# Transformer block of quantised cross-attention, rotary self-attention and routed feed-forward

A Trainium2 kernel in raw Bass, and a series of changes to it. Each change is traced through the code, then its result is given.

The kernel normalises `x_all` for the queries, quantises queries, keys and values, runs cross-attention over 8,192 context rows, then a self-attention stage and an expert feed-forward stage on the residual kept in `x_all`. The cross-attention loop walks 512 units, each one head and 128 queries: the tensor engine writes five score chunks per unit into two alternating PSUM slots, and the vector engine scales them into `score` while taking the row minimum. The scalar engine then writes `n_op` as bytes in four quarters, a transposing DMA from the sync queue turns each quarter into `pairs`, GPSIMD unpacks it into `nT`, and the tensor engine accumulates the value product in `pO`. Per head, `pO` is copied, its four groups are folded by matmuls, and the result is multiplied by the reciprocal denominators into `att_g`. Each engine runs its own instruction stream, and counting semaphores such as `s_m`, `s_mu`, `s_eu`, `s_n`, `s_un` and `s_av` order every hand-over.

## The inputs

The reference program's inputs, by name, type and shape:

~~~text
x: float32 [64, 64, 256]
ctx_2048: float32 [64, 128, 256]
L0_xattn_Wq: float32 [256, 256]
L0_xattn_bq: float32 [256]
L0_xattn_Wkv: float32 [256, 512]
L0_xattn_bkv: float32 [512]
L0_xattn_Wp: float32 [256, 256]
L0_xattn_bp: float32 [256]
L0_attn_Wq: float32 [256, 256]
L0_attn_Wk: float32 [256, 64]
L0_attn_Wv: float32 [256, 64]
L0_attn_Wout: float32 [256, 256]
L0_ffn_gate_w: float32 [8, 256]
L0_ffn_shared_wg: float32 [352, 256]
L0_ffn_shared_wu: float32 [352, 256]
L0_ffn_shared_wd: float32 [256, 352]
L0_ffn_exp_wg: float32 [8, 176, 256]
L0_ffn_exp_wu: float32 [8, 176, 256]
L0_ffn_exp_wd: float32 [8, 256, 176]
~~~

## The kernel

This version passes the check below. Parts that the changes do not touch are left out, as marked.

~~~python
from contextlib import ExitStack
import numpy as np
import concourse.bass as bass
from concourse import mybir
F32 = mybir.dt.float32
BF16 = mybir.dt.bfloat16
U16 = mybir.dt.uint16
U8 = mybir.dt.uint8
F16 = mybir.dt.float16
ACT = mybir.ActivationFunctionType
ALU = mybir.AluOpType
AX = mybir.AxisListType
P = 128
D = 256
DC = D // P
H = 16
HD = D // H
BANK = 512
ROUND = 12582912.0
LN255 = float(np.log(255.0))
EPS_STEP = 1e-8
LN_EPS = 1e-5
def build(nc, a, out):
    NT = a["x"].shape[0] * a["x"].shape[1]
    NK = a["ctx_T"].shape[1]
    QT, KT = NT // P, NK // P
    UNITS = H * QT
    CH = 2 * BANK
    NCH = NK // CH
    PARTS = 3
    KR = PARTS * HD
    CG = 4
    TG = 4
    NG = QT // TG
    x_t = a["x"].rearrange("b t d -> (b t) d").rearrange("(n p) d -> p n d", p=P)
    out_t = out.rearrange("b t d -> (b t) d").rearrange("(n p) d -> p n d", p=P)
    kT_d = nc.dram_tensor("keys_transposed", [H * KR, NK], BF16, kind="Internal").ap()
    qT_d = nc.dram_tensor("queries_transposed", [D, NT], BF16, kind="Internal").ap()
    v_d = nc.dram_tensor("value_integers", [H, P, KT * HD], F16, kind="Internal").ap()
    att_d = nc.dram_tensor("attention_outputs", [NG, P, TG, D], F32, kind="Internal").ap()
    top = ExitStack()
    with top:
        def sb(name, shape, dt, ctx=top):
            return ctx.enter_context(nc.sbuf_tensor(name, shape, dt))
        def ps(name, shape, dt, ctx):
            per_bank = BANK * 4 // mybir.dt.size(dt)
            used = int(np.prod(shape[1:]))
            whole = ctx.enter_context(nc.psum_tensor(name, [P, -(-used // per_bank) * per_bank], dt))
# ... lines 49 to 51 left out
        def sem(name, ctx=top):
            return ctx.enter_context(nc.semaphore(name))
# ... lines 54 to 77 left out
            def _(sp):
                sp.dma_start(x_all[:], x_t).then_inc(s_x, 16)
                for dst, src in ((wkv_sb, a["L0_xattn_Wkv"]), (wq_sb, a["L0_xattn_Wq"]), (wp_sb, a["L0_xattn_Wp"])):
                    sp.dma_start(dst[:], src.rearrange("(c p) n -> p c n", p=P)).then_inc(s_w, 16)
                sp.dma_start(bq_sb[:], a["L0_xattn_bq"].rearrange("(a n) -> a n", a=1)).then_inc(s_w, 16)
                sp.wait_ge(s_zero, 4)
                for r in range(PARTS):
                    sp.dma_start(bkv_sb[32 * r:32 * r + 1, :],
                                 a["L0_xattn_bkv"].rearrange("(a n) -> a n", a=1)).then_inc(s_w, 16)
                sp.wait_ge(s_w, 7 * 16)
                sp.wait_ge(s_x, 16)
            @block.gpsimd
            def _(pool):
                nc.gpsimd.memset(ident[:], 0.0).then_inc(s_zero, 1)
                nc.gpsimd.memset(ident_h[:], 0.0).then_inc(s_zero, 1)
                nc.gpsimd.memset(ones[:], 1.0)
                nc.gpsimd.memset(eps[:], LN_EPS).then_inc(s_zero, 1)
                nc.gpsimd.memset(bkv_sb[:], 0.0).then_inc(s_zero, 1)
                pool.wait_ge(s_zero, 4)
                for m in (ident, ident_h):
                    nc.gpsimd.affine_select(out=m[:], in_=m[:], compare_op=ALU.not_equal, fill=1.0, base=0,
                                            pattern=[[-1, P]], channel_multiplier=1).then_inc(s_id, 1)
                pool.wait_ge(s_id, 2)
        def layer_norm(which):
            with ExitStack() as ln:
# ... lines 103 to 105 left out
                with nc.Block() as block:
                    @block.vector
                    def _(dve):
                        for t in range(QT):
                            last = nc.vector.bn_stats(stats[:, t, :], x_all[:, t, :])
                        last.then_inc(s_st, 1)
                        dve.wait_ge(s_st, 1)
                        for t in range(QT):
                            last = nc.vector.bn_aggr(mean_var[:, t, :], stats[:, t, :])
                        last.then_inc(s_st, 1)
                        dve.wait_ge(s_sd, 1)
                        nc.vector.reciprocal(rstd[:], std[:])
                    @block.scalar
                    def _(act):
                        act.wait_ge(s_st, 2)
                        nc.scalar.activation(std[:], mean_var[:, :, 1], ACT.Sqrt, bias=eps[:]).then_inc(s_sd, 1)
        layer_norm("query")
        G = 2
        NI = KT // G
# ... lines 125 to 137 left out
        KC = H * KR // P
# ... lines 139 to 151 left out
        START = 2
        def after(it):
            return it + START + 1
# ... lines 155 to 158 left out
        with nc.Block() as block:
            cT_d = a["ctx_T"].rearrange("(c p) n -> p c n", p=P)
            @block.sync
            def _(sp):
                def load(it, i):
                    sp.dma_start(cT[i][:], cT_d[:, :, bass.ds(it * G * P, G * P)]).then_inc(s_c[i], 16)
                load(0, 0)
                load(1, 1)
                with sp.Fori(0, NI // 2 - 1) as k:
                    for i in range(2):
                        it = k * 2 + i
                        sp.wait_ge(s_kv, after(it))
                        load(it + 2, i)
            @block.gpsimd
            def _(pool):
                with pool.Fori(0, NI // 2) as k:
                    for i in range(2):
                        it = k * 2 + i
                        pool.wait_ge(s_kts, after(it))
                        pool.dma_start(kT_d.rearrange("(c p) n -> p c n", p=P)[:, :, bass.ds(it * G * P, G * P)],
                                       kT_s[i][:].rearrange("p c n g -> p c (n g)")).then_inc(s_kst[i], 16)
                for i in range(2):
                    pool.wait_ge(s_kst[i], 16 * (NI // 2))
# ... lines 182 to 241 left out
            def _(dve):
                dve.sem_inc(s_kp, START)
                Q = 32
# ... lines 245 to 256 left out
                def quantise(it, i):
                    LINKS = 9
# ... lines 259 to 281 left out
        NI_Q = QT // G
# ... lines 283 to 305 left out
        with nc.Block() as block:
            @block.gpsimd
            def _(pool):
                for it in range(NI_Q):
                    if it > 0:
                        pool.wait_ge(s_xt, it + 1)
                    for g in range(G):
                        t = it * G + g
                        last = nc.gpsimd.tensor_scalar(xn[:, g, :], x_all[:, t, :], mean_var[:, t, 0:1],
                                                       rstd[:, t:t + 1], ALU.subtract, ALU.mult)
                        last.then_inc(s_xn, 1)
            @block.tensor
            def _(pe):
# ... lines 319 to 371 left out
            def _(dve):
                dve.sem_inc(s_qi, 1)
                with dve.Fori(0, NI_Q) as it:
                    LINKS = 5
                    done = [0]
                    def link(ins):
                        done[0] += 1
                        ins.then_inc(s_qch, 1)
                        dve.wait_ge(s_qch, it * LINKS + done[0])
                    dve.wait_ge(s_qc, it + 2)
                    link(nc.vector.tensor_reduce(q_amax[:], heads(q_f[:]), AX.X, ALU.max, apply_absolute_value=True))
                    link(nc.vector.tensor_scalar(q_st[:], q_amax[:], 1.0 / 127.0, EPS_STEP, ALU.mult, ALU.max))
                    link(nc.vector.tensor_scalar(q_step[:, 0:UNITS].rearrange("p (h t) -> p t h", h=H)
                                                 [:, bass.ds(it * G, G), :], q_st[:], -1.0, None, ALU.mult))
                    link(nc.vector.reciprocal(q_rst[:], q_st[:]))
                    link(nc.vector.tensor_tensor(heads(q_a[:]), heads(q_f[:]), spread(q_rst[:]), ALU.mult))
                    dve.wait_ge(s_qtp, it + 1)
                    nc.vector.tensor_scalar(q_int[:], q_a[:], ROUND, ROUND, ALU.add, ALU.subtract).then_inc(s_qi, 1)
            @block.sync
            def _(sp):
                with sp.Fori(0, NI_Q) as it:
                    sp.wait_ge(s_qts, it + 2)
                    sp.dma_start(qT_d.rearrange("(c p) n -> p c n", p=P)[:, :, bass.ds(it * G * P, G * P)],
                                 qT_s[:].rearrange("p c g n -> p c (g n)")).then_inc(s_qst, 16)
                sp.wait_ge(s_qst, 16 * NI_Q)
# ... lines 397 to 413 left out
        VB = 8
        with nc.Block() as block:
            @block.gpsimd
            def _(pool):
                for i in range(2):
                    nc.gpsimd.memset(k_op[i].bitcast(F32), 0.0)
            @block.vector
            def _(dve):
                nc.vector.tensor_reduce(v_amax[:], v_f[:].rearrange("p t c -> p c t"), AX.X, ALU.max,
                                        apply_absolute_value=True).then_inc(s_v, 1)
                dve.wait_ge(s_vp, 1)
                nc.vector.tensor_reduce(v_col[:], pV[:], AX.X, ALU.max).then_inc(s_v, 1)
                dve.wait_ge(s_v, 2)
                nc.vector.tensor_scalar(v_step[:], v_col[:], 1.0 / 127.0, EPS_STEP, ALU.mult,
                                        ALU.max).then_inc(s_v, 1)
                dve.wait_ge(s_v, 3)
                for c in range(DC):
                    nc.vector.tensor_scalar(v_diag[:, c, :], ident[:], v_step[:, c:c + 1], None,
                                            ALU.mult).then_inc(s_v, 1)
                    nc.vector.tensor_scalar(wps_sb[:, c, :], wp_sb[:, c, :], v_step[:, c:c + 1], None, ALU.mult)
                dve.wait_ge(s_vp, 2)
                nc.vector.reciprocal(v_rst[:], pVB[:]).then_inc(s_v, 1)
                dve.wait_ge(s_v, 6)
                for b in range(KT // VB):
                    part = v_f[:, b * VB:(b + 1) * VB, :]
                    nc.vector.tensor_tensor(part, part, v_rst[:].unsqueeze(1).to_broadcast([P, VB, D]),
                                            ALU.mult).then_inc(s_vi, 1)
                    dve.wait_ge(s_vi, b + 1)
                    nc.vector.tensor_scalar(v_int[:, :, b * VB:(b + 1) * VB, :].rearrange("p h k d -> p k h d"),
# ... lines 443 to 445 left out
            def _(sp):
                sp.wait_ge(s_vr, KT // VB)
                sp.dma_start(v_d.rearrange("h p n -> p h n"), v_int[:].rearrange("p h k d -> p h (k d)")
                             ).then_inc(s_vd, 16)
                sp.wait_ge(s_vd, 16)
            @block.tensor
            def _(pe):
                pe.wait_ge(s_v, 1)
                for c in range(DC):
                    mm = nc.tensor.transpose(pV[:, c, :], v_amax[:, c * P:(c + 1) * P], ident[:])
                mm.then_inc(s_vp, 1)
                pe.wait_ge(s_v, 5)
                for c in range(DC):
                    mm = nc.tensor.matmul(pVB[:, c * P:(c + 1) * P], ones[:], v_diag[:, c, :], start=True, stop=True)
                mm.then_inc(s_vp, 1)
        vs.close()
        pre.close()
        WIDTH = ((4, 3, 4, 3, 2), (3, 4, 3, 4, 2))
        NM = len(WIDTH[0])
        RING = 2
        NE = 4
        EW = NK // NE
        EK = KT // NE
        EP = EK // 2
        PAIRS = KT // 2
        HEADS = NG * H
        PE_STEPS = "M2 M3 AV M4 N0 N1 FOLD".split()
        DVE_STEPS = "D0 BIAS FIN DEN D1 INV D2 D3 D4".split()
        ACT_STEPS = "E0 E1 E2 OC E3".split()
        assert NM % RING == 1 and all(sum(w) * BANK == NK for w in WIDTH)
        xs = ExitStack()
        q_op = [sb(f"q_op{i}", [P, TG * P], BF16, xs) for i in range(2)]
        v_st = [sb(f"v_st{i}", [P, KT * HD], F16, xs) for i in range(2)]
        v_op = [sb(f"v_op{i}", [P, KT, 32], F16, xs) for i in range(2)]
        step = [sb(f"step{i}", [P, TG], F32, xs) for i in range(2)]
        score = [sb(f"scores{i}", [P, NK], F32, xs) for i in range(2)]
        n_op = [sb(f"n_op{i}", [P, NK], U8, xs) for i in range(2)]
        pairs = [sb(f"pairs{i}", [P, PAIRS, P], U16, xs) for i in range(2)]
        nT = [sb(f"nT{i}", [P, KT, P], F16, xs) for i in range(2)]
        m_part = [sb(f"m_part{i}", [P, NM], F32, xs) for i in range(2)]
        m_rest = [sb(f"m_rest{i}", [P, NM], F32, xs) for i in range(2)]
        bias = [sb(f"bias{i}", [P, 1], F32, xs) for i in range(2)]
        e_sum = [sb(f"e_sum{i}", [P, TG, NE], F32, xs) for i in range(2)]
        den = sb("den", [P, TG], F32, xs)
        rden = sb("rden", [P, TG], F32, xs)
        oT = sb("oT", [P, TG, P], F32, xs)
        fold = sb("fold", [P, HD], F32, xs)
        att_g = sb("att_g", [P, TG, D], F32, xs)
        ring = [ps(f"ring{i}", [P, (4 - i) * BANK], F32, xs) for i in range(RING)]
        pO = ps("pO", [P, TG, P], F32, xs)
        s_k = [sem(f"head_keys_loaded{i}", xs) for i in range(2)]
        s_qh = [sem(f"head_queries_loaded{i}", xs) for i in range(2)]
        s_v = [sem(f"head_values_loaded{i}", xs) for i in range(2)]
        s_init = sem("values_padded", xs)
# ... lines 500 to 505 left out
        s_b = sem("bias_ready", xs)
        s_eu = sem("exp_done", xs)
        s_n = [[sem(f"turned{p}{j}", xs) for j in range(NE)] for p in range(2)]
        s_un = sem("integers_unpacked", xs)
        s_av = sem("value_product_done", xs)
        s_oc = sem("head_products_copied", xs)
        s_of = sem("head_products_folded", xs)
# ... lines 513 to 518 left out
        def scored(u, j):
            return u * NM + j + 1
        def exped(u, j):
            return u * NE + j + 1
        def ge(e, s, value):
            if not isinstance(value, int) or value > 0:
                e.wait_ge(s, value)
        def slot(u, j):
            return ring[(u * NM + j) % RING]
        def span(par, j):
            at = sum(WIDTH[par][:j]) * BANK
            return at, WIDTH[par][j]
        def to_come(hp, t, ahead):
            return (hp, t + ahead) if t + ahead < TG else (1 - hp, t + ahead - TG)
        def exists(u):
            return not isinstance(u, int) or 0 <= u < UNITS
        with nc.Block() as block:
            @block.sync
            def _(sp):
                def turn(u, t):
                    par = t % 2
                    for j in range(NE):
                        sp.wait_ge(s_eu, exped(u, j))
                        sp.sem_inc(s_go, 1)
                        sp.dma_start(pairs[par][:, j * EP:(j + 1) * EP, :],
                                     n_op[par][:, j * EW:(j + 1) * EW].bitcast(U16),
                                     transpose=True).then_inc(s_n[par][j], 16)
                for t in range(TG):
                    turn(t, t)
                with sp.Fori(1, HEADS) as i:
                    for t in range(TG):
                        turn(i * TG + t, t)
            @block.gpsimd
            def _(pool):
                def load_keys(g, h, b):
                    cols = bass.ds(g * TG * P, TG * P)
                    pool.dma_start(k_op[b][0:KR, :], kT_d[h * KR:(h + 1) * KR, :]).then_inc(s_k[b], 16)
                    for r in range(PARTS):
                        pool.dma_start(q_op[b][r * HD:(r + 1) * HD, :], qT_d[h * HD:(h + 1) * HD, cols]
                                       ).then_inc(s_qh[b], 16)
                def load_values(h, b):
# ... lines 560 to 574 left out
                def keys(g, h, i):
                    pool.wait_ge(s_mu, scored((i - 2) * TG + TG - 1, NM - 1))
                    stage_steps(g, h)
                    load_keys(g, h, h % 2)
                def store(g):
                    pool.wait_ge(s_fin, (g + 1) * H)
                    pool.sem_inc(s_turn, 1)
                    pool.dma_start(att_d[bass.ds(g, 1)].rearrange("a p t d -> (a p) t d"), att_g[:]).then_inc(s_as, 16)
                def unpack(u, t, j):
                    par = t % 2
                    pool.wait_ge(s_n[par][j], (u + 2 - par) * 8)
                    if j == 0:
                        ge(pool, s_av, u - 1)
# ... lines 588 to 590 left out
                    nc.gpsimd.tensor_copy(nT[par][:, j * EK:(j + 1) * EK, :].rearrange("p (a c) b -> p a c b", c=2), src
                                          ).then_inc(s_un, 1)
                def head(g, h, i):
                    for t in range(TG):
# ... lines 595 to 621 left out
                for h in range(H):
                    head(0, h, h)
                with pool.Fori(1, NG - 1) as g:
                    for h in range(H):
                        head(g, h, g * H + h)
                for h in range(H):
                    head(NG - 1, h, (NG - 1) * H + h)
                store(NG - 1)
                pool.wait_ge(s_as, 16 * NG)
            @block.tensor
            def _(pe):
                def scores(j, b, t):
                    at, width = span(t % 2, j)
                    for n in range(width):
                        mm = nc.tensor.matmul(slot(t, j)[:, n * BANK:(n + 1) * BANK], q_op[b][:, t * P:(t + 1) * P],
                                              k_op[b][:, at + n * BANK:at + (n + 1) * BANK], start=True, stop=True)
                    mm.then_inc(s_m, 1)
                def value_product(u, i, b, t):
                    pe.wait_ge(s_un, (u + 1) * NE)
                    if t == 0:
                        pe.wait_ge(s_vo, i + 1)
                        ge(pe, s_fin, i)
                    for n in range(KT):
                        mm = nc.tensor.matmul(pO[32 * (n % CG):32 * (n % CG) + 32, t, :], v_op[b][:, n, :],
                                              nT[t % 2][:, n, :], start=n < CG, stop=n >= KT - CG)
                    mm.then_inc(s_av, 1)
                def fold_groups(i):
                    pe.wait_ge(s_oc, i + 1)
                    for t in range(TG):
                        mm = nc.tensor.matmul(pO[:, t, 0:HD], oT[:, t, :], fold[:], start=True, stop=True)
                    mm.then_inc(s_of, 1)
                def period(i, hp, t):
                    u = i * TG + t
                    for x in PE_STEPS:
                        if x[0] in "MN":
                            j, ahead = int(x[1]), 1 if x[0] == "M" else 2
                            if exists(u + ahead):
                                b, to = to_come(hp, t, ahead)
                                if x == "N0" and to == 0:
                                    pe.wait_ge(s_k[b], (i + 2 - b) * 8 + 8)
                                    pe.wait_ge(s_qh[b], (i + 2 - b) * 24 + 24)
                                pe.wait_ge(s_mu, scored(u + ahead, j - RING))
                                scores(j, b, to)
                        elif x == "AV":
                            if exists(u - 2):
                                if t > 1:
                                    value_product(u - 2, i, hp, t - 2)
                                else:
                                    value_product(u - 2, i - 1, 1 - hp, t - 2 + TG)
                        elif t == 1 and exists(i - 1):
                            fold_groups(i - 1)
                pe.wait_ge(s_fold, CG)
                pe.wait_ge(s_k[0], 16)
                pe.wait_ge(s_qh[0], 16 * PARTS)
                for j in range(NM + 2):
                    if j >= RING:
                        pe.wait_ge(s_mu, j + 1 - RING)
                    scores(j % NM, 0, j // NM)
                for hp in range(2):
                    for t in range(TG):
                        period(hp, hp, t)
                with pe.Fori(1, HEADS // 2 - 1) as pair:
                    for hp in range(2):
                        for t in range(TG):
                            period(pair * 2 + hp, hp, t)
                for hp in range(2):
                    for t in range(TG):
                        period(HEADS - 2 + hp, hp, t)
                for t in range(TG - 2, TG):
                    value_product(UNITS - TG + t, HEADS - 1, 1, t)
                fold_groups(HEADS - 1)
            @block.vector
            def _(dve):
                def copy_scores(u, j, b, t):
                    at, width = span(t % 2, j)
                    first, last = at // EW, (at + width * BANK - 1) // EW
                    if j == 0 or first < last or at % EW == 0:
                        ge(dve, s_eu, exped(u - 2, last))
                    dve.wait_ge(s_m, scored(u, j))
                    nc.vector.tensor_scalar(score[t % 2][:, at:at + width * BANK], slot(t, j)[:, 0:width * BANK],
                                            step[b][:, t:t + 1], None, ALU.mult, ALU.min,
                                            accum_out=m_part[t % 2][:, j:j + 1]).then_inc(s_mu, 1)
                def make_bias(u, par):
                    dve.wait_ge(s_mu, scored(u, NM - 1))
                    nc.vector.tensor_scalar(m_rest[par][:], m_part[par][:], LN255, None, ALU.add, ALU.min,
                                            accum_out=bias[par][:]).then_inc(s_b, 1)
                def denominators(i, b):
                    dve.wait_ge(s_eu, exped(i * TG + TG - 1, NE - 1))
                    ge(dve, s_rd, i)
                    nc.vector.tensor_reduce(den[:], e_sum[b][:], AX.X, ALU.add).then_inc(s_den, 1)
                def invert(i):
                    dve.wait_ge(s_den, i + 1)
                    ge(dve, s_fin, i)
                    nc.vector.reciprocal(rden[:], den[:]).then_inc(s_rd, 1)
                def finish(i, g, h):
                    if h == 0:
                        ge(dve, s_as, g * 16)
                    dve.wait_ge(s_of, i + 1)
                    dve.wait_ge(s_rd, i + 1)
                    nc.vector.tensor_tensor(att_g[:, :, h * HD:(h + 1) * HD], pO[:, :, 0:HD],
                                            rden[:].unsqueeze(2).to_broadcast([P, TG, HD]), ALU.mult).then_inc(s_fin, 1)
                def period(g, h, t):
                    par, hp, i = t % 2, h % 2, g * H + h
                    u = i * TG + t
                    b, t1 = to_come(hp, t, 1)
                    for x in DVE_STEPS:
                        if x in ("D0", "D1", "D2", "D3", "D4"):
                            if exists(u + 1):
                                if x == "D0" and t1 == 0:
                                    dve.wait_ge(s_st, i + 2)
                                copy_scores(u + 1, int(x[1]), b, t1)
                        elif x == "BIAS":
                            make_bias(u, par)
                        elif t == 1 and exists(i - 1) and x != "FIN":
                            if x == "DEN":
                                denominators(i - 1, 1 - hp)
                            elif x == "INV":
                                invert(i - 1)
                        elif t == 2 and exists(i - 1) and x == "FIN":
                            finish(i - 1, g, (h - 1) % H)
                for i in range(2):
                    nc.vector.memset(q_op[i][:].bitcast(F32), 0.0).then_inc(s_pad, 1)
                for g in range(CG):
                    nc.vector.tensor_scalar(fold[32 * g:32 * g + 32, :], ident[32 * g:32 * g + 32, 32 * g:32 * g + HD],
                                            1.0, None, ALU.mult).then_inc(s_fold, 1)
                dve.wait_ge(s_st, 1)
                for j in range(NM):
                    copy_scores(0, j, 0, 0)
                for h in range(H):
                    for t in range(TG):
                        period(0, h, t)
                with dve.Fori(1, NG - 1) as g:
                    for h in range(H):
                        for t in range(TG):
                            period(g, h, t)
                for h in range(H):
                    for t in range(TG):
                        period(NG - 1, h, t)
                denominators(HEADS - 1, 1)
                invert(HEADS - 1)
                finish(HEADS - 1, NG - 1, H - 1)
            @block.scalar
            def _(act):
                def exponential(u, i, hp, t, j):
                    par = t % 2
                    if j == 0:
                        act.wait_ge(s_b, u + 1)
                        ge(act, s_av, u - 1)
                        if t == 0:
                            ge(act, s_den, i - 1)
                    nc.scalar.activation(n_op[par][:, j * EW:(j + 1) * EW], score[par][:, j * EW:(j + 1) * EW], ACT.Exp,
                                         bias=bias[par][:], scale=-1.0,
                                         accum_out=e_sum[hp][:, t, j:j + 1]).then_inc(s_eu, 1)
                def copy_products(i):
                    act.wait_ge(s_av, i * TG + TG)
                    ge(act, s_of, i)
                    nc.scalar.copy(oT[:], pO[:]).then_inc(s_oc, 1)
                def period(i, hp, t):
                    for x in ACT_STEPS:
                        if x[0] == "E":
                            exponential(i * TG + t, i, hp, t, int(x[1]))
                        elif t == 1 and exists(i - 1):
                            copy_products(i - 1)
                for hp in range(2):
                    for t in range(TG):
                        period(hp, hp, t)
                with act.Fori(1, HEADS // 2) as pair:
                    for hp in range(2):
                        for t in range(TG):
                            period(pair * 2 + hp, hp, t)
                copy_products(HEADS - 1)
        xs.close()
        pj = ExitStack()
        att = sb("att", [P, NG, TG, D], F32, pj)
        aT = [sb(f"aT{i}", [P, DC, P], F32, pj) for i in range(2)]
        bp_all = sb("bp_all", [P, D], F32, pj)
        pA = [ps(f"pA{i}", [P, DC, P], F32, pj) for i in range(2)]
        pY = [ps(f"pY{i}", [P, D], F32, pj) for i in range(2)]
        s_g = [sem(f"group_loaded{g}", pj) for g in range(NG)]
        s_at = sem("heads_transposed", pj)
        s_ac = sem("heads_transposed_copied", pj)
# ... lines 803 to 806 left out
        with nc.Block() as block:
            @block.sync
            def _(sp):
                for g in range(NG):
                    sp.dma_start(att[:, g], att_d[g]).then_inc(s_g[g], 16)
                    if g == 0:
                        sp.dma_start(x_all[:], x_t).then_inc(s_xa, 16)
                sp.dma_start(bp_all[:], a["L0_xattn_bp"].rearrange("(a n) -> a n", a=1).to_broadcast([P, D])
                             ).then_inc(s_xa, 16)
# ... lines 816 to 840 left out
            def _(act):
                act.sem_inc(s_ac, START)
                with act.Fori(0, QT // 2) as k:
                    for i in range(2):
                        t = k * 2 + i
                        act.wait_ge(s_at, after(t))
                        act.wait_ge(s_y, after(t - 2))
                        nc.scalar.copy(aT[i][:], pA[i]).then_inc(s_ac, 1)
            @block.vector
            def _(dve):
                dve.sem_inc(s_r, START)
                dve.wait_ge(s_xa, 2 * 16)
                nc.vector.tensor_tensor(x_all[:], x_all[:], bp_all[:].unsqueeze(1).to_broadcast([P, QT, D]),
                                        ALU.add).then_inc(s_xb, 1)
                dve.wait_ge(s_xb, 1)
                with dve.Fori(0, QT // 2) as k:
                    for i in range(2):
                        t = k * 2 + i
                        row = x_all[:, bass.ds(t, 1), :].rearrange("p a d -> p (a d)")
                        dve.wait_ge(s_y, after(t))
                        nc.vector.tensor_tensor(row, row, pY[i], ALU.add).then_inc(s_r, 1)
        pj.close()
        mid.close()
        B = 64
        NB = P // B
        KH = 4
        GH = H // KH
        KD = KH * HD
        QK = D + KD
        HC = P // HD
        RMS_EPS = 1e-6
# ... lines 872 to 900 left out
        with nc.Block() as block:
            @block.sync
            def _(sp):
                at = 0
                for src in (a["L0_attn_Wq"], a["L0_attn_Wk"], a["L0_attn_Wv"]):
                    n = src.shape[1]
                    sp.dma_start(wqkv_sb[:, :, at:at + n], src.rearrange("(c p) n -> p c n", p=P)).then_inc(s_sw, 16)
                    at += n
                sp.dma_start(wo_sb[:], a["L0_attn_Wout"].rearrange("(c p) n -> p c n", p=P)).then_inc(s_sw, 16)
                sp.dma_start(rope[:], a["rope"]).then_inc(s_sw, 16)
                sp.wait_ge(s_sw, 5 * 16)
            @block.gpsimd
            def _(pool):
                nc.gpsimd.memset(rms_eps[:], RMS_EPS).then_inc(s_ep, 1)
                for t in range(QT):
                    if t >= 2:
                        pool.wait_ge(s_yt, t - 1)
                    nc.gpsimd.tensor_scalar(y_n[t % 2][:], x_all[:, t, :], mean_var[:, t, 0:1], rstd[:, t:t + 1],
                                            ALU.subtract, ALU.mult).then_inc(s_yn, 1)
            @block.tensor
            def _(pe):
# ... lines 922 to 976 left out
            def _(dve):
# ... lines 978 to 987 left out
                for n, width in enumerate((D, KD)):
                    last = nc.vector.tensor_scalar(squares[:, :, n], squares[:, :, n], 1.0 / width, None, ALU.mult)
                last.then_inc(s_rm, 1)
                nc.vector.tensor_reduce(head_mask[:], ident[:].rearrange("p (h d) -> p h d", d=HD), AX.X, ALU.add)
                dve.wait_ge(s_rs, 1)
# ... lines 993 to 998 left out
        RT = 4
# ... lines 1000 to 1003 left out
        with nc.Block() as block:
            cos, sin = rope[:, 0, :], rope[:, 1, :]
            HH = HD // 2
            @block.vector
            def _(dve):
                for n in range(QT // RT):
                    qk = qkv[:, n * RT:(n + 1) * RT, 0:QK].rearrange("p t (h d) -> p t h d", d=HD)
                    r = rot[n % 2][:].rearrange("p t (h d) -> p t h d", d=HD)
                    for half in range(2):
                        to, frm = slice(half * HH, (half + 1) * HH), slice((1 - half) * HH, (2 - half) * HH)
                        nc.vector.tensor_tensor(r[:, :, :, to], qk[:, :, :, frm],
                                                sin[:, to].unsqueeze(1).unsqueeze(1).to_broadcast(
                                                    [P, RT, QK // HD, HH]), ALU.mult).then_inc(s_ro, 1)
                    dve.wait_ge(s_ro, 2 * n + 2)
                    nc.vector.tensor_tensor(qk, qk, cos.unsqueeze(1).unsqueeze(1).to_broadcast([P, RT, QK // HD, HD]),
                                            ALU.mult).then_inc(s_rc, 1)
                    dve.wait_ge(s_rc, n + 1)
                    nc.vector.tensor_tensor(qk, qk, r, ALU.add)
# ... lines 1022 to 1061 left out
        with nc.Block() as block:
# ... lines 1063 to 1069 left out
            def _(pool):
                pool.sem_inc(s_bd, DC * NB * START)
                for i in range(2):
                    nc.gpsimd.memset(v_bd[i][:], 0.0).then_inc(s_vz, 1)
                def place_keys(t, i):
                    pool.wait_ge(s_qkc, after(t))
                    pool.wait_ge(s_l, after(t - 2))
                    for c in range(DC):
                        for b in range(NB):
                            nc.gpsimd.tensor_tensor(
                                k_bd[i][:, c, b], kT[i][:, c, b * B:(b + 1) * B].unsqueeze(1).to_broadcast([P, HC, B]),
                                head_mask[:].unsqueeze(2).to_broadcast([P, HC, B]), ALU.mult).then_inc(s_bd, 1)
                def step(t, i, left):
                    if left >= 2:
                        place_keys(t + 2, i)
                place_keys(0, 0)
                place_keys(1, 1)
                pipelined(pool, step)
# ... lines 1088 to 1151 left out
            def _(act):
                for s in (s_kr, s_qkc, s_p, s_pc, s_ect):
                    act.sem_inc(s, START)
                def gather(t, i):
# ... lines 1156 to 1158 left out
                    nc.scalar.copy(k_rep[i][:].rearrange("p (k g) d -> p k g d", g=GH),
                                   k_src.unsqueeze(2).to_broadcast([P, KH, GH, HD])).then_inc(s_kr, 1)
                def copy_keys(t, i):
                    act.wait_ge(s_qk, after(t))
# ... lines 1163 to 1166 left out
                def exponential(t, i):
                    act.wait_ge(s_ls, after(t))
                    act.wait_ge(s_pt, after(t - 2))
                    act.wait_ge(s_lc, 2 * after(t - 2))
                    nc.scalar.activation(prob[i][:], l_sub[i][:], ACT.Exp,
                                         scale=rms_r[:, bass.ds(t, 1), 0:1].rearrange("p a b -> p (a b)")
                                         ).then_inc(s_p, 1)
# ... lines 1174 to 1194 left out
            def _(dve):
# ... lines 1196 to 1198 left out
                def place_values(t, i):
# ... lines 1200 to 1202 left out
                    for b in range(NB):
                        for half in range(2):
                            rows = slice(half * B, (half + 1) * B)
                            src = own if b == half else other
                            nc.vector.tensor_copy(v_bd[i][rows, b, :, half, :], src[rows]).then_inc(s_vb, 1)
                def maximum(t, i):
                    dve.wait_ge(s_l, after(t))
                    nc.vector.tensor_reduce(l_max[:], pL[i][:], AX.X, ALU.max).then_inc(s_lm, 1)
                def shift(t, i):
                    dve.wait_ge(s_lm, after(t))
# ... lines 1213 to 1215 left out
                def step(t, i, left):
                    dve.wait_ge(s_p, after(t))
                    nc.vector.tensor_reduce(p_sum[:], prob[i][:], AX.X, ALU.add).then_inc(s_lc, 1)
                    dve.wait_ge(s_lc, 2 * after(t - 1) + 1)
                    nc.vector.reciprocal(p_rec[:], p_sum[:]).then_inc(s_lc, 1)
# ... lines 1221 to 1225 left out
                    nc.vector.tensor_tensor(enc[:], pE.rearrange("p (h d) -> p h d", d=HD),
                                            p_rec[:].unsqueeze(2).to_broadcast([P, H, HD]), ALU.mult).then_inc(s_ec, 1)
                    if left >= 1:
                        shift(t + 1, 1 - i)
# ... lines 1230 to 1232 left out
                    dve.wait_ge(s_o, after(t))
                    nc.vector.tensor_tensor(row, row, pG, ALU.add).then_inc(s_x2, 1)
                place_values(0, 0)
                place_values(1, 1)
# ... lines 1237 to 1242 left out
        E = a["gate"].shape[1]
        F = a["down"].shape[0]
        NE = a["member"].shape[0] // PARTS
        SH = NE - E
        NF = -(-F // P)
        rows = [min(P, F - f * P) for f in range(NF)]
        TB = 4
        NBLK = QT // TB
        SCALE = 2.5
# ... lines 1252 to 1288 left out
        with nc.Block() as block:
            @block.sync
            def _(sp):
                sp.dma_start(gate_sb[:], a["gate"].rearrange("(c p) n -> p c n", p=P)).then_inc(s_gw, 16)
                for dst, src in ((wg_sb, a["up_gate"]), (wu_sb, a["up"])):
                    sp.dma_start(dst[:], src.rearrange("(c p) n -> p c n", p=P)).then_inc(s_mw, 16)
                sp.dma_start(member_f[:], a["member"]).then_inc(s_mw, 16)
                whole = F // P
                sp.dma_start(wd_sb[:, 0:whole, :], a["down"][0:whole * P, :].rearrange("(c p) n -> p c n", p=P)
                             ).then_inc(s_mw, 16)
                sp.dma_start(wd_sb[0:rows[-1], NF - 1, :], a["down"][(NF - 1) * P:F, :]).then_inc(s_mw, 16)
            @block.gpsimd
            def _(pool):
                nc.gpsimd.memset(before[:], 1.0).then_inc(s_bf, 1)
                pool.wait_ge(s_bf, 1)
                nc.gpsimd.affine_select(out=before[:], in_=before[:], compare_op=ALU.is_ge, fill=0.0, base=-1,
                                        pattern=[[1, E], [-1, E]], channel_multiplier=0).then_inc(s_bf, 1)
# ... lines 1306 to 1333 left out
            def _(act):
                for t in range(QT):
                    act.wait_ge(s_zt, t + 1)
                    nc.scalar.copy(zT[:, :, t, :], pZ[t % 2][:]).then_inc(s_zc, 1)
                act.wait_ge(s_r, 1)
                nc.scalar.activation(score[:], pR[:], ACT.Sigmoid).then_inc(s_sc, 1)
                act.wait_ge(s_mw, 5 * 16)
                nc.scalar.copy(member[:], member_f[:])
                act.wait_ge(s_wt, 1)
                nc.scalar.copy(wT[:, 0:QT * P // 2], pW[0:PARTS * NE, 0:QT * P // 2])
            @block.vector
            def _(dve):
# ... lines 1346 to 1350 left out
                for t in range(QT):
                    if t >= 2:
                        dve.wait_ge(s_zt, t - 1)
                    nc.vector.tensor_scalar(z_n[t % 2][:], x_all[:, t, :], mean_var[:, t, 0:1], rstd[:, t:t + 1],
                                            ALU.subtract, ALU.mult).then_inc(s_zn, 1)
                mine = score[:].unsqueeze(3).to_broadcast([P, QT, E, E])
                other = score[:].unsqueeze(2).to_broadcast([P, QT, E, E])
# ... lines 1358 to 1397 left out
        with nc.Block() as block:
            @block.tensor
            def _(pe):
                for s in (s_up, s_d):
                    pe.sem_inc(s, START)
                def up(blk, f, i):
# ... lines 1404 to 1411 left out
                    nc.tensor.matmul(pWt[i][0:r, :], member[:, cols], wT[:, bass.ds(blk * TB * P, TB * P)],
                                     start=True, stop=True).then_inc(s_up, 1)
                def down(blk, t):
                    m = blk * TB + t
# ... lines 1416 to 1428 left out
            def _(act):
                act.sem_inc(s_si, START)
                with act.Fori(0, NBLK) as blk:
                    for f in range(NF):
                        n = blk * NF + f
                        act.wait_ge(s_up, after(n))
                        act.wait_ge(s_hu, after(n - 2))
                        nc.scalar.activation(h_gate[f % 2][0:rows[f], :], pGt[f % 2][0:rows[f], :],
                                             ACT.Silu).then_inc(s_si, 1)
            @block.vector
            def _(dve):
                for s in (s_hu, s_h, s_a):
                    dve.sem_inc(s, START)
                def gated(blk, f, i):
                    dve.wait_ge(s_si, after(blk * NF + f))
                    dve.wait_ge(s_h, after(blk * NF + f - 2))
                    nc.vector.tensor_tensor(h_up[i][0:rows[f], :], h_gate[i][0:rows[f], :], pUp[i][0:rows[f], :],
                                            ALU.mult).then_inc(s_hu, 1)
                def weighted(blk, f, i):
                    dve.wait_ge(s_hu, after(blk * NF + f))
                    dve.wait_ge(s_d, after(blk * TB - 1))
                    nc.vector.tensor_tensor(hidden[0:rows[f], f, :], h_up[i][0:rows[f], :], pWt[i][0:rows[f], :],
                                            ALU.mult).then_inc(s_h, 1)
                with dve.Fori(0, NBLK) as blk:
                    for f in range(NF):
                        gated(blk, f, f % 2)
                        weighted(blk, f, f % 2)
                    for t in range(TB):
                        m = blk * TB + t
                        row = x_all[:, bass.ds(m, 1), :].rearrange("p a d -> p (a d)")
                        dve.wait_ge(s_d, after(m))
                        nc.vector.tensor_tensor(row, row, pDn[t % 2], ALU.add).then_inc(s_a, 1)
            @block.sync
            def _(sp):
                with sp.Fori(0, NBLK) as blk:
                    sp.wait_ge(s_a, after(TB * (blk + 1) - 1))
                    sp.dma_start(out_t[:, bass.ds(blk * TB, TB), :], x_all[:, bass.ds(blk * TB, TB), :]
                                 ).then_inc(s_out, 16)
                sp.wait_ge(s_out, 16 * NBLK)
        m2.close()
        mo.close()
_INS = ["x", "L0_xattn_Wq", "L0_xattn_bq", "L0_xattn_Wkv", "L0_xattn_bkv", "L0_xattn_Wp", "L0_xattn_bp",
# ... lines 1471 to 1478 left out
def lay_out(inputs):
# ... lines 1480 to 1494 left out
    arrays["member"] = np.tile(of[None, :] == np.arange(hidden // width)[:, None], (3, 1)).astype(np.float32)
    return arrays
def kernel(**inputs):
# ... lines 1498 to 1501 left out
    args = {n: nc.dram_tensor(f"in_{n}", v.shape, mybir.dt.from_np(v.dtype), kind="ExternalInput").ap()
            for n, v in arrays.items()}
    out = nc.dram_tensor("out_0", arrays["x"].shape, F32, kind="ExternalOutput").ap()
# ... lines 1505 to 1508 left out
~~~

## The check

Each version is built for the chip and then run in the instruction-level simulator with its race detector on. The run must end, and the outputs must be finite and agree with the reference within bounds. A version can fail by a data race (a PSUM bank conflict among them), a semaphore race, a deadlock, NaN or inf, wrong values, a read of memory that it has not written, or a refusal by the build. The simulator fills memory that was never written with NaN and refuses most reads of bytes that still belong to an earlier tile.

## Change 1, to the kernel above

This one passes the check and is taken as given; a later change starts from it.

~~~diff
--- before.py
+++ after.py
@@ -469,9 +469,9 @@
         EP = EK // 2
         PAIRS = KT // 2
         HEADS = NG * H
-        PE_STEPS = "M2 M3 AV M4 N0 N1 FOLD".split()
+        PE_STEPS = "M2 M3 AV0 M4 AV1 N0 N1 FOLD".split()
         DVE_STEPS = "D0 BIAS FIN DEN D1 INV D2 D3 D4".split()
-        ACT_STEPS = "E0 E1 E2 OC E3".split()
+        ACT_STEPS = "E0 E1 OC E2 E3".split()
         assert NM % RING == 1 and all(sum(w) * BANK == NK for w in WIDTH)
         xs = ExitStack()
         q_op = [sb(f"q_op{i}", [P, TG * P], BF16, xs) for i in range(2)]
@@ -539,6 +539,9 @@
                     par = t % 2
                     for j in range(NE):
                         sp.wait_ge(s_eu, exped(u, j))
+                        if exists(u - 2):
+                            sp.sem_inc(s_go, 1)
+                            sp.wait_ge(s_un, exped(u - 2, j))
                         sp.sem_inc(s_go, 1)
                         sp.dma_start(pairs[par][:, j * EP:(j + 1) * EP, :],
                                      n_op[par][:, j * EW:(j + 1) * EW].bitcast(U16),
@@ -636,15 +639,17 @@
                         mm = nc.tensor.matmul(slot(t, j)[:, n * BANK:(n + 1) * BANK], q_op[b][:, t * P:(t + 1) * P],
                                               k_op[b][:, at + n * BANK:at + (n + 1) * BANK], start=True, stop=True)
                     mm.then_inc(s_m, 1)
-                def value_product(u, i, b, t):
-                    pe.wait_ge(s_un, (u + 1) * NE)
-                    if t == 0:
+                def value_product(u, i, b, t, half):
+                    if half == 0:
+                        pe.wait_ge(s_un, (u + 1) * NE)
+                    if half == 0 and t == 0:
                         pe.wait_ge(s_vo, i + 1)
                         ge(pe, s_fin, i)
-                    for n in range(KT):
+                    for n in range(half * KT // 2, (half + 1) * KT // 2):
                         mm = nc.tensor.matmul(pO[32 * (n % CG):32 * (n % CG) + 32, t, :], v_op[b][:, n, :],
                                               nT[t % 2][:, n, :], start=n < CG, stop=n >= KT - CG)
-                    mm.then_inc(s_av, 1)
+                    if half == 1:
+                        mm.then_inc(s_av, 1)
                 def fold_groups(i):
                     pe.wait_ge(s_oc, i + 1)
                     for t in range(TG):
@@ -662,12 +667,12 @@
                                     pe.wait_ge(s_qh[b], (i + 2 - b) * 24 + 24)
                                 pe.wait_ge(s_mu, scored(u + ahead, j - RING))
                                 scores(j, b, to)
-                        elif x == "AV":
+                        elif x[0] == "A":
                             if exists(u - 2):
                                 if t > 1:
-                                    value_product(u - 2, i, hp, t - 2)
+                                    value_product(u - 2, i, hp, t - 2, int(x[2]))
                                 else:
-                                    value_product(u - 2, i - 1, 1 - hp, t - 2 + TG)
+                                    value_product(u - 2, i - 1, 1 - hp, t - 2 + TG, int(x[2]))
                         elif t == 1 and exists(i - 1):
                             fold_groups(i - 1)
                 pe.wait_ge(s_fold, CG)
@@ -688,7 +693,8 @@
                     for t in range(TG):
                         period(HEADS - 2 + hp, hp, t)
                 for t in range(TG - 2, TG):
-                    value_product(UNITS - TG + t, HEADS - 1, 1, t)
+                    for half in range(2):
+                        value_product(UNITS - TG + t, HEADS - 1, 1, t, half)
                 fold_groups(HEADS - 1)
             @block.vector
             def _(dve):
@@ -766,9 +772,10 @@
                     par = t % 2
                     if j == 0:
                         act.wait_ge(s_b, u + 1)
-                        ge(act, s_av, u - 1)
                         if t == 0:
                             ge(act, s_den, i - 1)
+                    if exists(u - 2):
+                        act.wait_ge(s_n[par][j], (u - par) * 8)
                     nc.scalar.activation(n_op[par][:, j * EW:(j + 1) * EW], score[par][:, j * EW:(j + 1) * EW], ACT.Exp,
                                          bias=bias[par][:], scale=-1.0,
                                          accum_out=e_sum[hp][:, t, j:j + 1]).then_inc(s_eu, 1)
~~~

## Change 2, on top of change 1

This one passes the check and is taken as given; some later changes start from it.

~~~diff
--- before.py
+++ after.py
@@ -635,6 +635,10 @@
             def _(pe):
                 def scores(j, b, t):
                     at, width = span(t % 2, j)
+                    if j == NM - 1 or j == NM - 3:
+                        for n in range(2):
+                            nc.tensor.matmul(slot(t, j)[:, n * BANK:(n + 1) * BANK], q_op[b][:, t * P:(t + 1) * P],
+                                             k_op[b][:, at + n * BANK:at + (n + 1) * BANK], start=True, stop=True)
                     for n in range(width):
                         mm = nc.tensor.matmul(slot(t, j)[:, n * BANK:(n + 1) * BANK], q_op[b][:, t * P:(t + 1) * P],
                                               k_op[b][:, at + n * BANK:at + (n + 1) * BANK], start=True, stop=True)
~~~

## Change 3, on top of change 2

~~~diff
--- before.py
+++ after.py
@@ -470,8 +470,8 @@
         PAIRS = KT // 2
         HEADS = NG * H
         PE_STEPS = "M2 M3 AV0 M4 AV1 N0 N1 FOLD".split()
-        DVE_STEPS = "D0 BIAS FIN DEN D1 INV D2 D3 D4".split()
-        ACT_STEPS = "E0 E1 OC E2 E3".split()
+        DVE_STEPS = "D0 BIAS D1 D2 D3 INV D4".split()
+        ACT_STEPS = "DEN E0 FIN E1 OC E2 E3".split()
         assert NM % RING == 1 and all(sum(w) * BANK == NK for w in WIDTH)
         xs = ExitStack()
         q_op = [sb(f"q_op{i}", [P, TG * P], BF16, xs) for i in range(2)]
@@ -487,6 +487,7 @@
         bias = [sb(f"bias{i}", [P, 1], F32, xs) for i in range(2)]
         e_sum = [sb(f"e_sum{i}", [P, TG, NE], F32, xs) for i in range(2)]
         den = sb("den", [P, TG], F32, xs)
+        den_parts = sb("den_parts", [P, TG, NE], F32, xs)
         rden = sb("rden", [P, TG], F32, xs)
         oT = sb("oT", [P, TG, P], F32, xs)
         fold = sb("fold", [P, HD], F32, xs)
@@ -742,13 +743,13 @@
                                 copy_scores(u + 1, int(x[1]), b, t1)
                         elif x == "BIAS":
                             make_bias(u, par)
-                        elif t == 1 and exists(i - 1) and x != "FIN":
+                        elif t == 1 and exists(i - 1):
                             if x == "DEN":
                                 denominators(i - 1, 1 - hp)
                             elif x == "INV":
                                 invert(i - 1)
-                        elif t == 2 and exists(i - 1) and x == "FIN":
-                            finish(i - 1, g, (h - 1) % H)
+                            else:
+                                finish(i - 1, g, (h - 1) % H)
                 for i in range(2):
                     nc.vector.memset(q_op[i][:].bitcast(F32), 0.0).then_inc(s_pad, 1)
                 for g in range(CG):
@@ -767,9 +768,7 @@
                 for h in range(H):
                     for t in range(TG):
                         period(NG - 1, h, t)
-                denominators(HEADS - 1, 1)
                 invert(HEADS - 1)
-                finish(HEADS - 1, NG - 1, H - 1)
             @block.scalar
             def _(act):
                 def exponential(u, i, hp, t, j):
@@ -783,24 +782,46 @@
                     nc.scalar.activation(n_op[par][:, j * EW:(j + 1) * EW], score[par][:, j * EW:(j + 1) * EW], ACT.Exp,
                                          bias=bias[par][:], scale=-1.0,
                                          accum_out=e_sum[hp][:, t, j:j + 1]).then_inc(s_eu, 1)
+                def denominators(i, b):
+                    act.wait_ge(s_eu, exped(i * TG + TG - 1, NE - 1))
+                    ge(act, s_rd, i)
+                    for t in range(TG):
+                        last = nc.scalar.activation(den_parts[:, t, :], e_sum[b][:, t, :], ACT.Copy,
+                                                    accum_out=den[:, t:t + 1])
+                    last.then_inc(s_den, 1)
+                def finish(i, g, h):
+                    if h == 0:
+                        ge(act, s_as, g * 16)
+                    act.wait_ge(s_of, i + 1)
+                    act.wait_ge(s_rd, i + 1)
+                    for t in range(TG):
+                        last = nc.scalar.mul(att_g[:, t, h * HD:(h + 1) * HD], pO[:, t, 0:HD], rden[:, t:t + 1])
+                    last.then_inc(s_fin, 1)
                 def copy_products(i):
                     act.wait_ge(s_av, i * TG + TG)
                     ge(act, s_of, i)
                     nc.scalar.copy(oT[:], pO[:]).then_inc(s_oc, 1)
-                def period(i, hp, t):
+                def period(g, h, t):
+                    hp, i = h % 2, g * H + h
                     for x in ACT_STEPS:
                         if x[0] == "E":
                             exponential(i * TG + t, i, hp, t, int(x[1]))
-                        elif t == 1 and exists(i - 1):
+                        elif t == 1 and exists(i - 1) and x == "DEN":
+                            denominators(i - 1, 1 - hp)
+                        elif t == 1 and exists(i - 1) and x == "OC":
                             copy_products(i - 1)
-                for hp in range(2):
+                        elif t == 2 and exists(i - 1) and x == "FIN":
+                            finish(i - 1, g, (h - 1) % H)
+                for h in range(H):
                     for t in range(TG):
-                        period(hp, hp, t)
-                with act.Fori(1, HEADS // 2) as pair:
-                    for hp in range(2):
+                        period(0, h, t)
+                with act.Fori(1, NG) as g:
+                    for h in range(H):
                         for t in range(TG):
-                            period(pair * 2 + hp, hp, t)
+                            period(g, h, t)
+                denominators(HEADS - 1, 1)
                 copy_products(HEADS - 1)
+                finish(HEADS - 1, NG - 1, H - 1)
         xs.close()
         pj = ExitStack()
         att = sb("att", [P, NG, TG, D], F32, pj)
~~~

The change issues `denominators` and `finish` from the scalar engine, keeps `invert` on the vector engine, and regroups the scalar loops by g and h. Two things are to be checked: whether the waits on `s_den`, `s_rd`, `s_of` and `s_fin` order every use of `den`, `rden` and `pO` without a cycle, and whether the vector `period` issues only `invert` from its t == 1 branch.

For head i - 1, DEN runs in scalar period 4i + 1. It waits for `s_rd` at i - 1, so `invert(i - 2)` has read `den`. `invert(i - 1)` waits for `s_den` at i and `s_fin` at i - 1, so `finish(i - 2)` has read `rden`. FIN, in scalar period 4i + 2, waits for `s_of` and `s_rd` at i, and `value_product` of unit 4i waits for `s_fin` at i before rewriting `pO`.

These waits run one way. INV of vector period 4i + 1 follows D3, which needs E3 of unit 4i, and needs DEN; both precede E0 of 4i + 1. FOLD of PE period 4i + 1 needs OC, plus D3 and D4 through N0 and N1. FIN stands one scalar period after OC, behind an E0 whose BIAS follows a D0 that needs N0 of PE period 4i + 1, and the PE awaits it only in period 4i + 2, past FOLD. No circle closes.

`DVE_STEPS` holds D0 to D4, BIAS and INV. Earlier branches take the D names and BIAS, so in the t == 1 branch x is INV and the arms for `denominators` and `finish` are unreachable. With the tail call, `invert` runs once for each of 128 heads.

Verdict: it passes the check.

Result: the version passed the check.

## Change 4, on top of change 2

~~~diff
--- before.py
+++ after.py
@@ -470,8 +470,8 @@
         PAIRS = KT // 2
         HEADS = NG * H
         PE_STEPS = "M2 M3 AV0 M4 AV1 N0 N1 FOLD".split()
-        DVE_STEPS = "D0 BIAS FIN DEN D1 INV D2 D3 D4".split()
-        ACT_STEPS = "E0 E1 OC E2 E3".split()
+        DVE_STEPS = "D0 BIAS D1 D2 D3 INV D4".split()
+        ACT_STEPS = "DEN E0 FIN E1 OC E2 E3".split()
         assert NM % RING == 1 and all(sum(w) * BANK == NK for w in WIDTH)
         xs = ExitStack()
         q_op = [sb(f"q_op{i}", [P, TG * P], BF16, xs) for i in range(2)]
@@ -487,6 +487,7 @@
         bias = [sb(f"bias{i}", [P, 1], F32, xs) for i in range(2)]
         e_sum = [sb(f"e_sum{i}", [P, TG, NE], F32, xs) for i in range(2)]
         den = sb("den", [P, TG], F32, xs)
+        den_parts = sb("den_parts", [P, TG, NE], F32, xs)
         rden = sb("rden", [P, TG], F32, xs)
         oT = sb("oT", [P, TG, P], F32, xs)
         fold = sb("fold", [P, HD], F32, xs)
@@ -742,13 +743,8 @@
                                 copy_scores(u + 1, int(x[1]), b, t1)
                         elif x == "BIAS":
                             make_bias(u, par)
-                        elif t == 1 and exists(i - 1) and x != "FIN":
-                            if x == "DEN":
-                                denominators(i - 1, 1 - hp)
-                            elif x == "INV":
-                                invert(i - 1)
-                        elif t == 2 and exists(i - 1) and x == "FIN":
-                            finish(i - 1, g, (h - 1) % H)
+                        elif t == 1 and exists(i - 1):
+                            invert(i - 1)
                 for i in range(2):
                     nc.vector.memset(q_op[i][:].bitcast(F32), 0.0).then_inc(s_pad, 1)
                 for g in range(CG):
@@ -767,9 +763,7 @@
                 for h in range(H):
                     for t in range(TG):
                         period(NG - 1, h, t)
-                denominators(HEADS - 1, 1)
                 invert(HEADS - 1)
-                finish(HEADS - 1, NG - 1, H - 1)
             @block.scalar
             def _(act):
                 def exponential(u, i, hp, t, j):
@@ -783,24 +777,46 @@
                     nc.scalar.activation(n_op[par][:, j * EW:(j + 1) * EW], score[par][:, j * EW:(j + 1) * EW], ACT.Exp,
                                          bias=bias[par][:], scale=-1.0,
                                          accum_out=e_sum[hp][:, t, j:j + 1]).then_inc(s_eu, 1)
+                def denominators(i, b):
+                    act.wait_ge(s_eu, exped(i * TG + TG - 1, NE - 1))
+                    ge(act, s_rd, i)
+                    for t in range(TG):
+                        last = nc.scalar.activation(den_parts[:, t, :], e_sum[b][:, t, :], ACT.Copy,
+                                                    accum_out=den[:, t:t + 1])
+                    last.then_inc(s_den, 1)
+                def finish(i, g, h):
+                    if h == 0:
+                        ge(act, s_as, g * 16)
+                    act.wait_ge(s_of, i + 1)
+                    act.wait_ge(s_rd, i + 1)
+                    for t in range(TG):
+                        last = nc.scalar.mul(att_g[:, t, h * HD:(h + 1) * HD], pO[:, t, 0:HD], rden[:, t:t + 1])
+                    last.then_inc(s_fin, 1)
                 def copy_products(i):
                     act.wait_ge(s_av, i * TG + TG)
                     ge(act, s_of, i)
                     nc.scalar.copy(oT[:], pO[:]).then_inc(s_oc, 1)
-                def period(i, hp, t):
+                def period(g, h, t):
+                    hp, i = h % 2, g * H + h
                     for x in ACT_STEPS:
                         if x[0] == "E":
                             exponential(i * TG + t, i, hp, t, int(x[1]))
-                        elif t == 1 and exists(i - 1):
+                        elif t == 1 and exists(i - 1) and x == "DEN":
+                            denominators(i - 1, 1 - hp)
+                        elif t == 1 and exists(i - 1) and x == "OC":
                             copy_products(i - 1)
-                for hp in range(2):
+                        elif t == 2 and exists(i - 1) and x == "FIN":
+                            finish(i - 1, g, (h - 1) % H)
+                for h in range(H):
                     for t in range(TG):
-                        period(hp, hp, t)
-                with act.Fori(1, HEADS // 2) as pair:
-                    for hp in range(2):
+                        period(0, h, t)
+                with act.Fori(1, NG) as g:
+                    for h in range(H):
                         for t in range(TG):
-                            period(pair * 2 + hp, hp, t)
+                            period(g, h, t)
+                denominators(HEADS - 1, 1)
                 copy_products(HEADS - 1)
+                finish(HEADS - 1, NG - 1, H - 1)
         xs.close()
         pj = ExitStack()
         att = sb("att", [P, NG, TG, D], F32, pj)
~~~

The change has the scalar engine run `denominators` and `finish` through per-t instructions, leaving the vector engine `invert` and two uncalled definitions. Two things are to be checked: whether FIN at t == 2 can complete before `value_product` next writes `pO`, with neither engine waiting on the other in a circle, and whether one increment of `s_den` on the last activation covers all four columns of `den`.

AV0 of PE period 4i + 2 is `value_product` of unit 4i, and it waits for `s_fin` at i, the increment of `finish(i - 1)`. FIN stands in scalar period 4i + 2 behind E0. E0 needs BIAS of vector period 4i + 2, behind D0, which copies chunk 0 of unit 4i + 3; the PE wrote that chunk as N0 of period 4i + 1. `s_of` at i comes from FOLD of that PE period, and `s_rd` at i from INV of vector period 4i + 1. FOLD needs OC of scalar period 4i + 1, and OC needs AV1, which the PE issues before FOLD. The `s_n` wait of E0 reaches the PE through `unpack` of unit 4i - 2, which asks `s_av` for 4i - 3, an increment of PE period 4i - 2. The `s_as` wait at h == 0 needs a store whose `s_fin` count comes from earlier finishes on the scalar queue. Each of these needs precedes AV0 in PE order, so `pO` is read first and no circle forms.

`denominators` issues four activations, t = 0 to 3, each with `accum_out=den[:, t:t + 1]`, and puts `s_den` on the fourth. The PSUM page of the Trainium skill calls ScalarE's queue strict FIFO and says an engine-attached update fires on completion. The increment thus follows all four columns, and `invert` reads `den` only after it.

Verdict: it passes the check.

Result: the version passed the check.

## Change 5, to the kernel above

~~~diff
--- before.py
+++ after.py
@@ -480,7 +480,7 @@
         step = [sb(f"step{i}", [P, TG], F32, xs) for i in range(2)]
         score = [sb(f"scores{i}", [P, NK], F32, xs) for i in range(2)]
         n_op = [sb(f"n_op{i}", [P, NK], U8, xs) for i in range(2)]
-        pairs = [sb(f"pairs{i}", [P, PAIRS, P], U16, xs) for i in range(2)]
+        pairs = [sb(f"pairs{i}", [P, PAIRS, P], F16, xs) for i in range(2)]
         nT = [sb(f"nT{i}", [P, KT, P], F16, xs) for i in range(2)]
         m_part = [sb(f"m_part{i}", [P, NM], F32, xs) for i in range(2)]
         m_rest = [sb(f"m_rest{i}", [P, NM], F32, xs) for i in range(2)]
@@ -541,7 +541,7 @@
                         sp.wait_ge(s_eu, exped(u, j))
                         sp.sem_inc(s_go, 1)
                         sp.dma_start(pairs[par][:, j * EP:(j + 1) * EP, :],
-                                     n_op[par][:, j * EW:(j + 1) * EW].bitcast(U16),
+                                     n_op[par][:, j * EW:(j + 1) * EW].bitcast(F16),
                                      transpose=True).then_inc(s_n[par][j], 16)
                 for t in range(TG):
                     turn(t, t)
~~~

The change declares `pairs` as F16 instead of U16 and views `n_op` as F16 for the transposing DMA. Two things are to be checked: whether every two-byte pattern of `n_op`, including those that read as NaN or infinity in F16, reaches `pairs` unaltered and is accepted, and whether `unpack` still takes the same bytes from `pairs` into `nT`.

`make_bias` sets `bias` to the row's minimum score plus `LN255`, and `exponential` takes exp of `bias` minus the score. The element at the minimum is therefore 255 within the table's error, so its byte in `n_op` is 0xFF or 0xFE. An F16 upper byte holds the sign, five exponent bits and two mantissa bits; both values set every exponent bit and leave the mantissa nonzero, which is NaN for any lower byte.

The odd column of a pair supplies the upper byte. Each unit has 128 rows with such a maximum, and bytes 125 to 127 at odd columns read as NaN too. Unit 0 has par 0, so the transposes out of `n_op[0]` meet these patterns first, as F16 source elements that are not finite. The simulator does not accept them. On a chip the crossbar reorders two-byte elements, and no page says that it changes their bytes.

`pairs` keeps 32 × 128 × 2 = 8,192 bytes per partition, and `unpack` still waits on `s_n[par][j]`, but the transpose that feeds it is stopped at its source.

Verdict: it produces NaN or inf.

Result: the version produced NaN or inf.

~~~text
NonfiniteError: n_op0 has 3 nan elements, 0.002288818359375%
~~~
